# Re-ordered attention front end: LayerNorm and score-weight work moved between the Scalar and Vector engines, residual matmuls issued ahead of the attention product, and warm-up counts retuned

A Trainium2 kernel in raw Bass, reviewed for correctness before it was run.

## The reference

~~~python
import numpy as np
import jax
import jax.numpy as jnp
def _softmax(x, axis=-1):
    return jax.nn.softmax(x, axis=axis)
def _gelu(x):
    return jax.nn.gelu(x, approximate=True)
def _silu(x):
    return jax.nn.silu(x)
def _sigmoid(x):
    return jax.nn.sigmoid(x)
def _layernorm(x, axis=-1, eps=1e-05):
    m = jnp.mean(x, axis=axis, keepdims=True)
    v = jnp.var(x, axis=axis, keepdims=True)
    return (x - m) / jnp.sqrt(v + eps)
def _scatter_add(tgt, idx, src, axis=0):
    return tgt.at[idx].add(src)
def _segment_sum(src, seg, n):
    return jax.ops.segment_sum(src, seg, n)
kernel_name = 'mk_xattn_ffn_d1_seqx_r8_6cf414'
def setup_inputs(seed: int=0):
    np.random.seed(seed)
    _w = jnp.asarray
    def _rec_inputs():
        import jax
        import jax.numpy as jnp
        _rk = jax.random.key(seed)
        x = 7.22e-05 + 1 * jax.random.normal(jax.random.fold_in(_rk, 1), (2, 512, 128), jnp.float32)
        _lenS = 512 - jax.random.randint(jax.random.fold_in(_rk, 7), (2,), 0, max(1, 512 // 4) + 1, jnp.int32)
        _lenS2 = 77 - jax.random.randint(jax.random.fold_in(_rk, 8), (2,), 0, max(1, 77 // 4) + 1, jnp.int32)
        _ctx_1024P = jax.random.normal(jax.random.fold_in(_rk, 11), (2, 16, 128), jnp.float32)
        _ctx_1024c = jax.random.dirichlet(jax.random.fold_in(_rk, 511), 0.3 * jnp.ones((16,), jnp.float32), (2, 77))
        _ctx_1024t = jnp.einsum('bsk,bkd->bsd', _ctx_1024c, _ctx_1024P)
        _ctx_1024t = _ctx_1024t * jax.lax.rsqrt(jnp.mean(jnp.square(_ctx_1024t)) + 1e-12) * 0.953939
        ctx_1024 = 4.13588e-05 + 0.999923 * (_ctx_1024t + 0.3 * jax.random.normal(jax.random.fold_in(_rk, 611), (2, 77, 128), jnp.float32))
        return (x, ctx_1024)
    x, ctx_1024 = _rec_inputs()
    def _L0_xattn_setup():
        import jax, jax.numpy as jnp
        import numpy as np
        D = 128
        B, SQ, SKV = (4, 256, 256)
        key = jax.random.key(seed)
        ks = jax.random.split(key, 8)
        s = 1.0 / np.sqrt(D)
        return {'x': jax.random.normal(ks[0], (B, SQ, D), jnp.float32), 'context': jax.random.normal(ks[1], (B, SKV, D), jnp.float32), 'Wq': jax.random.uniform(ks[2], (D, D), jnp.float32, -s, s), 'bq': jnp.zeros((D,), jnp.float32), 'Wk': jax.random.uniform(ks[3], (D, D), jnp.float32, -s, s), 'bk': jnp.zeros((D,), jnp.float32), 'Wv': jax.random.uniform(ks[4], (D, D), jnp.float32, -s, s), 'bv': jnp.zeros((D,), jnp.float32)}
    _L0_xattn_all = _L0_xattn_setup()
    _L0_xattn_in = {k: v for k, v in _L0_xattn_all.items() if k in ('Wq', 'bq', 'Wk', 'bk', 'Wv', 'bv')}
    del _L0_xattn_all
    def _L0_ffn_setup():
        import jax, jax.numpy as jnp
        import numpy as np
        B, S, D, E, K = (4, 256, 128, 8, 2)
        H = 4 * D
        key = jax.random.key(seed)
        ks = jax.random.split(key, 4)
        sc = lambda n: 1.0 / np.sqrt(n)
        return {'x': jax.random.normal(ks[0], (B, S, D), jnp.float32), 'gate_w': jax.random.normal(ks[1], (D, E), jnp.float32) * sc(D), 'gate_b': jnp.zeros((E,), jnp.float32), 'w1': jax.random.normal(ks[2], (E, D, H), jnp.float32) * sc(D), 'b1': jnp.zeros((E, H), jnp.float32), 'w2': jax.random.normal(ks[3], (E, H, D), jnp.float32) * sc(H), 'b2': jnp.zeros((E, D), jnp.float32)}
    _L0_ffn_all = _L0_ffn_setup()
    _L0_ffn_in = {k: v for k, v in _L0_ffn_all.items() if k in ('gate_w', 'gate_b', 'w1', 'b1', 'w2', 'b2')}
    del _L0_ffn_all
    return {'x': x, 'ctx_1024': ctx_1024, 'L0_xattn_Wq': _L0_xattn_in['Wq'], 'L0_xattn_bq': _L0_xattn_in['bq'], 'L0_xattn_Wk': _L0_xattn_in['Wk'], 'L0_xattn_bk': _L0_xattn_in['bk'], 'L0_xattn_Wv': _L0_xattn_in['Wv'], 'L0_xattn_bv': _L0_xattn_in['bv'], 'L0_ffn_gate_w': _L0_ffn_in['gate_w'], 'L0_ffn_gate_b': _L0_ffn_in['gate_b'], 'L0_ffn_w1': _L0_ffn_in['w1'], 'L0_ffn_b1': _L0_ffn_in['b1'], 'L0_ffn_w2': _L0_ffn_in['w2'], 'L0_ffn_b2': _L0_ffn_in['b2']}
def reference(x, ctx_1024, L0_xattn_Wq, L0_xattn_bq, L0_xattn_Wk, L0_xattn_bk, L0_xattn_Wv, L0_xattn_bv, L0_ffn_gate_w, L0_ffn_gate_b, L0_ffn_w1, L0_ffn_b1, L0_ffn_w2, L0_ffn_b2):
    import jax
    import jax.numpy as jnp
    def _L0_xattn_ref(x, context, Wq, bq, Wk, bk, Wv, bv):
        import jax, jax.numpy as jnp
        import numpy as np
        D = 128
        B, SQ, SKV = (4, 256, 256)
        Q = x @ Wq + bq
        K = context @ Wk + bk
        V = context @ Wv + bv
        scale = 1.0 / np.sqrt(D).astype(np.float32)
        scores = jnp.einsum('bqd,bkd->bqk', Q, K) * scale
        attn = jax.nn.softmax(scores, axis=-1)
        out = jnp.einsum('bqk,bkd->bqd', attn, V)
        return out
    def _L0_ffn_ref(x, gate_w, gate_b, w1, b1, w2, b2):
        import jax, jax.numpy as jnp
        import numpy as np
        B, S, D, E, K = (4, 256, 128, 8, 2)
        H = 4 * D
        Bx, Sx, Dx = x.shape
        n_exp = w1.shape[0]
        logits = jnp.einsum('bsd,de->bse', x, gate_w) + gate_b
        scores = jax.nn.softmax(logits, axis=-1)
        topk_s, topk_i = jax.lax.top_k(scores, K)
        onehot = jax.nn.one_hot(topk_i, n_exp, dtype=scores.dtype)
        dispatch = jnp.einsum('bske,bsk->bse', onehot, topk_s)
        xf = x.reshape(-1, Dx)
        wf = dispatch.reshape(-1, n_exp)
        out = jnp.zeros_like(xf)
        for i in range(n_exp):
            wi = wf[:, i:i + 1]
            h = jax.nn.relu(xf * wi @ w1[i] + b1[i])
            y = h @ w2[i] + b2[i]
            out = jnp.where(wi > 0, y, out)
        return out.reshape(Bx, Sx, Dx)
    x = x + _L0_xattn_ref(_layernorm(x, axis=-1), ctx_1024, L0_xattn_Wq, L0_xattn_bq, L0_xattn_Wk, L0_xattn_bk, L0_xattn_Wv, L0_xattn_bv)
    x = x + _L0_ffn_ref(_layernorm(x, axis=-1), L0_ffn_gate_w, L0_ffn_gate_b, L0_ffn_w1, L0_ffn_b1, L0_ffn_w2, L0_ffn_b2)
    return x
_drawn_inputs = setup_inputs
def setup_inputs(seed=0):
    import zlib
    import numpy as np
    out = dict(_drawn_inputs(seed))
    spreads = {'L0_xattn_bq': (0.0, 0.312),
     'L0_xattn_bk': (0.0, 0.8),
     'L0_xattn_bv': (0.0, 0.1),
     'L0_ffn_gate_b': (0.0, 0.1),
     'L0_ffn_b1': (0.0, 0.1),
     'L0_ffn_b2': (0.0, 0.1)}
    factors = {}
    for name, (base, spread) in spreads.items():
        noise = np.random.default_rng([zlib.crc32(name.encode()), seed]).standard_normal(out[name].shape)
        drawn = base * np.exp(spread * noise) if base else spread * noise
        out[name] = jnp.asarray(drawn.astype(out[name].dtype))
    for name, factor in factors.items():
        out[name] = (out[name] * factor).astype(out[name].dtype)
    return out
~~~

## The kernel before

This version passed the check below.

Parts that the change does not touch are left out, as marked.

~~~python
from contextlib import ExitStack
import concourse.bass as bass
from concourse import mybir
F32 = mybir.dt.float32
BF16 = mybir.dt.bfloat16
F16 = mybir.dt.float16
U32 = mybir.dt.uint32
I32 = mybir.dt.int32
ALU = mybir.AluOpType
ACT = mybir.ActivationFunctionType
AX_X = mybir.AxisListType.X
P = 128
EPS = 1e-5
LOG_TINY = -87.33654
BIG = 4096.0
def xattn_moe_kernel(nc, x, ctx_in, Wq, bq, Wk, bk, Wv, bv, gate_w, gate_b, w1, b1, w2, b2, out):
    B, SQ, D = x.shape
    SKV = ctx_in.shape[1]
    E, _, H = w1.shape
    N = B * SQ
    I = SQ // P
    T = B * I
    S = E - 1
    J = S + T
    C = H // P
    SCALE = 1.0 / float(D) ** 0.5
    EXT = D + E
    ROW = EXT + 2
    RING = 4
    NB2 = E * D // P
    assert D == P and H == C * P and SKV <= P and B == 2 and E == 8 and T == S + 1
    rows_dram = nc.dram_tensor("token_rows", [N, ROW], F32).ap()
    b2_dram = nc.dram_tensor("b2_parts", [3, E * D], BF16).ap()
    with ExitStack() as ctx:
        def sb(name, shape, dt=F32):
            return ctx.enter_context(nc.sbuf_tensor(name, shape, dt))
        def sem(name):
            return ctx.enter_context(nc.semaphore(name))
        bank = [ctx.enter_context(nc.psum_tensor(f"bank{i}", [P, 512], F32)) for i in range(8)]
# ... lines 40 to 107 left out
        y_sb = sb("y_sb", [P, J, D])
        x_loaded = [sem(f"x_loaded{b}") for b in range(B)]
        ctx_loaded, wq_loaded, wk_loaded, wv_loaded = (sem(n) for n in (
            "ctx_loaded", "wq_loaded", "wk_loaded", "wv_loaded"))
# ... lines 112 to 116 left out
        ident_ready, consts_ready, centre_ready, ones_bf_ready, ones_row_ready, warm_ready = (sem(n) for n in (
            "ident_ready", "consts_ready", "centre_ready", "ones_bf_ready", "ones_row_ready", "warm_ready"))
        ctxT_ps, wqT_ps, kT_ps, sw_ps, vT_ps, v_ps, gwc_ps = (sem(n) for n in (
            "ctxT_ps", "wqT_ps", "kT_ps", "sw_ps", "vT_ps", "v_ps", "gwc_ps"))
        ctxT_ready, wqT_ready, kT_ready, gwc_ready, score_w_ready, vT_ready, v_ready = (sem(n) for n in (
            "ctxT_ready", "wqT_ready", "kT_ready", "gwc_ready", "score_w_ready", "vT_ready", "v_ready"))
        var_ready, rstd_ready, shift_ready = sem("var_ready"), sem("rstd_ready"), sem("shift_ready")
        act_xn_ready, dve_xn_ready, xT_ps, xT_ready = sem("act_xn_ready"), sem("dve_xn_ready"), sem("xT_ps"), sem("xT_ready")
        s_ps, max_ready, p_ready, pT_ps, pT_ready = (sem(n) for n in (
            "s_ps", "max_ready", "p_ready", "pT_ps", "pT_ready"))
        pn_ready, x1_ps, stats_ready = sem("pn_ready"), sem("x1_ps"), sem("stats_ready")
        xg_ready, x1_ready, zd_ready, ez_ready = (sem(n) for n in ("xg_ready", "x1_ready", "zd_ready", "ez_ready"))
        pick_ready, weight_ready, esum_ready = sem("pick_ready"), sem("weight_ready"), sem("esum_ready")
        lo_ready, pool_hot_ready, means_ready = sem("lo_ready"), sem("pool_hot_ready"), sem("means_ready")
# ... lines 131 to 139 left out
        act_h_ps, act_h_ready, dve_h_ps, dve_h_ready = (sem(n) for n in (
            "act_h_ps", "act_h_ready", "dve_h_ps", "dve_h_ready"))
        x_dram = x.rearrange("b (p i) d -> b p i d", i=I)
        rows_store = rows_dram.rearrange("(b p i) c -> b p i c", b=B, i=I)
        out_dram = out.rearrange("b s d -> (b s) d")
        s_bank, pT_bank, xT_bank = [bank[0], bank[1]], [bank[2], bank[3]], [bank[6], bank[7]]
        def s_tile(b, i, n=SKV + E):
            return s_bank[b][:, i * (SKV + E):i * (SKV + E) + n]
        def x1_tile(b, i):
            return bank[4 + 2 * b + i // 2][:, (i % 2) * EXT:(i % 2 + 1) * EXT]
        def w1_of(j, c):
            return (w1_sb[:, j] if j < S else w1_more[:, j - S])[:, c * P:(c + 1) * P]
        def w2_of(j, c):
            return w2_sb[:, j, c, :] if j < S else w2_more[:, j - S, c, :]
        def b1_of(j, c):
            return b1T[:, j + 1, c:c + 1] if j < S else b1_more[:, j - S, c:c + 1]
        def b2_of(j):
            return b2_rows[:, (j + 1) * D:(j + 2) * D] if j < S else b2_more[:, j - S, :]
        xsT_bank = [bank[6], bank[0]]
        act_h_bank, dve_h_bank = [bank[4], bank[2]], [bank[5], bank[3]]
        y_bank = [bank[7], bank[1]]
        HALF = C // 2
        POOL_HOT = 3
        WARM = [24, 9, 4, 4, 10, 4, 4, 60, 30, 40, 4]
        def is_a_tile(eng, tiles, j):
            return eng.If(tiles > j)
        block = ctx.enter_context(nc.Block())
        @block.sync
        def _(sp):
            sp.dma_start(x_sb[:, 0, :, 0:D], x_dram[0]).then_inc(x_loaded[0], 16)
            sp.dma_start(ctx_sb[:, :, :], ctx_in.rearrange("b s d -> s b d")).then_inc(ctx_loaded, 16)
            sp.dma_start(wq_sb[:, :], Wq).then_inc(wq_loaded, 16)
            sp.dma_start(bq_sb[:, :], bq.rearrange("(d a) -> d a", a=1)).then_inc(bq_loaded, 16)
            sp.dma_start(x_sb[:, 1, :, 0:D], x_dram[1]).then_inc(x_loaded[1], 16)
            sp.dma_start(wv_sb[:, :], Wv).then_inc(wv_loaded, 16)
            sp.dma_start(bv_col[:, :], bv.rearrange("(d a) -> d a", a=1)).then_inc(bv_col_loaded, 16)
            sp.dma_start(bv_sb[:, :], bv.rearrange("(a d) -> a d", a=1)).then_inc(wv_loaded, 16)
            sp.dma_start(gb_sb[:, :], gate_b.rearrange("(a e) -> a e", a=1).to_broadcast([P, E])).then_inc(gate_loaded, 16)
            sp.dma_start(b2_sb[:, :], b2.rearrange("e d -> (e d)").rearrange("(p f) -> p f", p=P)).then_inc(b2_loaded, 16)
            sp.dma_start(b1_sb[:, :], b1.rearrange("e (c q) -> (e c) q", q=P)).then_inc(b1_loaded, 16)
            for lo_e, hi_e in ((1, E // 2), (E // 2, E)):
                sp.dma_start(w1_sb[:, lo_e - 1:hi_e - 1], w1[lo_e:hi_e].rearrange("e d h -> d e h")).then_inc(experts_loaded, 16)
                for e in range(lo_e, hi_e):
                    sp.dma_start(w2_sb[:, e - 1], w2[e].rearrange("(c p) d -> p c d", p=P)).then_inc(experts_loaded, 16)
            sp.wait_ge(parts_ready, 1)
            sp.dma_start(b2_dram.rearrange("j (p f) -> p j f", p=P), part[:, :, :]).then_inc(b2_stored, 16)
            sp.wait_ge(b2_stored, 16)
            sp.dma_start(b2_rows[:, :], b2_dram).then_inc(b2_ready, 16)
            for b in range(B):
                sp.wait_ge(x1_ready, 2 * (b + 1))
                sp.dma_start(rows_store[b][:, :, 0:EXT], rows[:, b, :, 0:EXT]).then_inc(rows_stored, 16)
            sp.wait_ge(means_ready, B)
# ... lines 192 to 216 left out
        def _(pool):
            made = [0]
            def step(ins):
                made[0] += 1
                ins.then_inc(pool_chain, 1)
            step(pool.memset(ident[:, :], 0.0))
            pool.memset(ones_bf[:, :], 1.0).then_inc(ones_bf_ready, 1)
            pool.wait_ge(pool_chain, 1)
            pool.affine_select(out=ident[:, :], in_=ident[:, :], compare_op=ALU.not_equal, fill=1.0, base=0,
                               pattern=[[-1, P]], channel_multiplier=1).then_inc(ident_ready, 1)
            step(pool.memset(centre[:, :], -1.0 / D))
# ... lines 228 to 240 left out
            for b in range(B):
                inverse_root(varp, rstd, b, b + 1)
            pool.affine_select(out=before[:, :], in_=before[:, :], compare_op=ALU.is_gt, fill=0.0, base=0,
                               pattern=[[1, P]], channel_multiplier=-1)
            pool.memset(minus_e[:, :], -1.0)
            pool.memset(ntile[:, 0:1], 0.0)
            pool.memset(chosen[:, T, :], 0.0)
            for tensor, pattern, base, scale in ((lo_iota, [[1, P]], 0, 0), (e_iota, [[1, E]], 0, 0), (j_iota, [[1, J]], 0, 0),
                                                 (j_less_e, [[1, T], [-1, E]], S - 1, 0), (thr, [[P, T]], P, 0),
                                                 (token, [[SQ, B], [1, I]], 0, I)):
                at = tensor[:, :, :] if tensor is j_less_e else tensor[:, :]
                last = pool.iota(at, pattern=pattern, base=base, channel_multiplier=scale,
                                 allow_small_or_imprecise_dtypes=True)
            last.then_inc(consts_ready, 1)
            pool.wait_ge(b2_loaded, 16)
# ... lines 256 to 266 left out
            pool.wait_ge(weight_ready, 1)
            step(pool.tensor_tensor(weighted[:, :], weight[:, :], rstd2[:, :], ALU.mult))
            pool.wait_ge(pool_chain, made[0])
            pool.wait_ge(esum_ready, 1)
            pool.tensor_tensor(rows[:, :, :, EXT + 1], weighted[:, :].rearrange("p (b i) -> p b i", b=B),
                               inv_esum[:, :].rearrange("p (b i) -> p b i", b=B), ALU.mult).then_inc(rows_ready, 1)
            pool.wait_ge(lo_ready, 1)
            for t in range(T - POOL_HOT, T):
                ins = pool.tensor_scalar(lo_hot[:, t, :], lo_iota[:, :], lo[:, t:t + 1], None, ALU.is_equal)
            ins.then_inc(pool_hot_ready, 1)
            def gather(j):
                pool.indirect_dma_start(gat[:, j, :], None, rows_dram,
                                        bass.IndirectOffsetOnAxis(src_row[:, j:j + 1], 0)).then_inc(gathered[j % RING], 16)
            def scatter(j):
                pool.wait_ge(y_ready, j + 1)
                pool.indirect_dma_start(out_dram, bass.IndirectOffsetOnAxis(dst_row[:, j:j + 1], 0), y_sb[:, j, :], None,
                                        bounds_check=N - 1, oob_is_err=False).then_inc(
                                            y_stored if j < T else late_stored[j - T], 16)
            pool.wait_ge(rows_stored, 32 * B)
            pool.wait_ge(src_ready, 1)
# ... lines 287 to 294 left out
            for j in range(J):
# ... lines 296 to 301 left out
                if j < T:
                    scatter(j)
                else:
                    with pool.If(tiles > j):
                        scatter(j)
        @block.scalar
        def _(act):
            act.wait_ge(warm_ready, 1)
            act.activation(warm[:, :], warm[:, :], ACT.Exp)
            act.dma_start(wk_sb[:, :], Wk).then_inc(wk_loaded, 16)
            act.dma_start(bk_sb[:, :], bk.rearrange("(d a) -> d a", a=1)).then_inc(bk_loaded, 16)
            act.dma_start(gw_sb[:, :], gate_w).then_inc(gw_loaded, 16)
            act.wait_ge(ctxT_ps, 1)
            act.copy(ctxT[:, :, :], bank[0][:, 0:B * SKV].rearrange("p (b s) -> p b s", b=B)).then_inc(ctxT_ready, 1)
            act.wait_ge(kT_ps, 1)
            act.wait_ge(bk_loaded, 16)
            act.activation(kT[:, :, :], bank[2][:, 0:B * SKV].rearrange("p (b s) -> p b s", b=B), ACT.Identity,
                           bias=bk_sb[:, 0:1]).then_inc(kT_ready, 1)
            def normalize(b):
                act.wait_ge(x_loaded[b], 16)
                act.wait_ge(shift_ready, b + 1)
                for t in range(b * I, b * I + I // 2):
                    act.activation(xn[:, b, t - b * I], x_sb[:, b, t - b * I, 0:D], ACT.Identity, bias=shift[:, t:t + 1],
                                   scale=rstd[:, t:t + 1]).then_inc(act_xn_ready, 1)
            normalize(0)
            act.wait_ge(xT_ps, 1)
            act.copy(xT[:, 0], xT_bank[0][:, :].rearrange("p (i q) -> p i q", i=I)).then_inc(xT_ready, 1)
            normalize(1)
            act.wait_ge(vT_ps, 1)
            act.wait_ge(bv_col_loaded, 16)
            act.activation(vT[:, :, :], bank[2][:, 0:B * SKV].rearrange("p (b s) -> p b s", b=B), ACT.Identity,
                           bias=bv_col[:, 0:1]).then_inc(vT_ready, 1)
            for b in range(B):
                act.wait_ge(max_ready, b + 1)
                for i in range(I):
                    act.activation(p_sb[:, b, i], s_tile(b, i, SKV), ACT.Exp, bias=nsmax[:, b, i:i + 1], scale=SCALE,
                                   accum_out=ssum[:, b, i:i + 1]).then_inc(p_ready, 1)
            act.wait_ge(pT_ps, 2)
            act.wait_ge(pT_ready, 1)
            act.copy(pT[:, 1], pT_bank[1][0:SKV, :].rearrange("p (i q) -> p i q", i=I)).then_inc(pT_ready, 1)
            for k in range(2 * B):
                act.wait_ge(stats_ready, k + 1)
                act.copy(rows[:, k // 2, k % 2 * 2:k % 2 * 2 + 2, 0:EXT],
                         bank[4 + k][:, 0:2 * EXT].rearrange("p (i d) -> p i d", i=2)).then_inc(x1_ready, 1)
            act.wait_ge(zd_ready, 1)
            act.activation(ez[:, :, :], zd[:, :, :], ACT.Exp).then_inc(ez_ready, 1)
            def copy_xsT(j):
                act.wait_ge(xsT_ps, j + 1)
                act.copy(xsT[:, j % 2], xsT_bank[j % 2][:, 0:P]).then_inc(xsT_ready, 1)
            def relu_half(j):
                if j >= S:
                    act.wait_ge(more_loaded[j - S], 64)
                act.wait_ge(act_h_ps, j + 1)
                for c in range(HALF):
                    act.activation(hT[:, j % 2, c], act_h_bank[j % 2][:, c * P:(c + 1) * P], ACT.Relu,
                                   bias=b1_of(j, c)).then_inc(act_h_ready, 1)
            act.wait_ge(table_ready, 1)
            tiles = act.value_load(table[0:1, T:T + 1], min_val=T, max_val=J)
            def step_and_next(j):
# ... lines 361 to 363 left out
                elif j + 1 < J:
# ... lines 365 to 368 left out
                    with act.Else():
                        relu_half(j)
                else:
                    relu_half(j)
            copy_xsT(0)
# ... lines 374 to 376 left out
        def _(dve):
            made = [0]
            def step(ins):
                made[0] += 1
                ins.then_inc(dve_chain, 1)
                return made[0]
            def settled(at=None):
                dve.wait_ge(dve_chain, made[0] if at is None else at)
            def over_e(a, n=E):
                return a.unsqueeze(2).to_broadcast([a.shape[0], a.shape[1], n])
            def over_t(a, n=T):
                return a.unsqueeze(1).to_broadcast([a.shape[0], n, a.shape[1]])
            def variance(src, b, stats, mv, varp):
                for i in range(I):
                    last = step(dve.bn_stats(stats[:, b * I + i, :], src(i)))
                for i in range(I):
                    settled(last - I + 1 + i)
                    step(dve.bn_aggr(mv[:, b * I + i, :], stats[:, b * I + i, :]))
                settled()
                t = slice(b * I, (b + 1) * I)
                dve.tensor_scalar(varp[:, t], mv[:, t, 1], EPS, None, ALU.add).then_inc(var_ready, 1)
            def row_shift(b):
                ts = slice(b * I, (b + 1) * I)
                dve.wait_ge(rstd_ready, b + 1)
                step(dve.tensor_tensor(mean_n[:, ts], mv[:, ts, 0], rstd[:, ts], ALU.mult))
                settled()
                dve.tensor_scalar(shift[:, ts], mean_n[:, ts], -1.0, 1.0, ALU.mult, ALU.add).then_inc(shift_ready, 1)
            def normalize(b):
                for t in range(b * I + I // 2, (b + 1) * I):
                    dve.tensor_scalar(xn[:, b, t - b * I], x_sb[:, b, t - b * I, 0:D], rstd[:, t:t + 1], shift[:, t:t + 1],
                                      ALU.mult, ALU.add).then_inc(dve_xn_ready, 1)
            dve.memset(warm[:, :], 0.0).then_inc(warm_ready, 1)
            dve.wait_ge(x_loaded[0], 16)
            variance(lambda i: x_sb[:, 0, i, 0:D], 0, stats, mv, varp)
            dve.wait_ge(bq_loaded, 16)
            step(dve.tensor_scalar(bq_share[:, :], bq_sb[:, :], 1.0 / D, None, ALU.mult))
            settled()
            dve.wait_ge(wqT_ps, 1)
            dve.tensor_scalar(wqT[:, :], bank[1][:, 0:P], bq_share[:, 0:1], None, ALU.add).then_inc(wqT_ready, 1)
            dve.wait_ge(x_loaded[1], 16)
            variance(lambda i: x_sb[:, 1, i, 0:D], 1, stats, mv, varp)
            row_shift(0)
            dve.wait_ge(shift_ready, 1)
            normalize(0)
            row_shift(1)
            dve.wait_ge(gwc_ps, 1)
            dve.tensor_copy(score_w[:, :, SKV:], over_t(bank[4][:, 0:E], B)).then_inc(gwc_ready, 1)
            dve.wait_ge(sw_ps, 1)
            dve.tensor_copy(score_w[:, :, 0:SKV], bank[3][:, 0:B * SKV].rearrange("p (b s) -> p b s", b=B)).then_inc(
                score_w_ready, 1)
            dve.wait_ge(shift_ready, 2)
            normalize(1)
            step(dve.tensor_tensor(std[:, :], varp[:, :], rstd[:, :], ALU.mult))
            def row_max(b):
                dve.wait_ge(s_ps, b + 1)
                step(dve.tensor_reduce(smax[:, b], s_bank[b][:, 0:I * (SKV + E)].rearrange(
                    "p (i s) -> p i s", i=I)[:, :, 0:SKV], AX_X, ALU.max))
                settled()
                dve.tensor_scalar(nsmax[:, b], smax[:, b], -SCALE, None, ALU.mult).then_inc(max_ready, 1)
            def softmax(b):
                dve.wait_ge(p_ready, I * (b + 1))
                step(dve.reciprocal(sinv[:, b], ssum[:, b]))
                dve.tensor_tensor(x_sb[:, b, :, D:], s_bank[b][:, 0:I * (SKV + E)].rearrange(
                    "p (i s) -> p i s", i=I)[:, :, SKV:], over_e(std[:, b * I:(b + 1) * I]), ALU.mult).then_inc(xg_ready, 1)
                settled()
                dve.tensor_tensor(pn_sb[:, b], p_sb[:, b], over_e(sinv[:, b], SKV), ALU.mult).then_inc(pn_ready, 1)
            row_max(0)
            dve.wait_ge(xT_ps, 2)
            dve.wait_ge(xT_ready, 1)
            dve.tensor_copy(xT[:, 1], xT_bank[1][:, :].rearrange("p (i q) -> p i q", i=I)).then_inc(xT_ready, 1)
            dve.wait_ge(v_ps, 1)
            dve.tensor_copy(v_sb[:, :, :], bank[3][0:SKV, 0:B * EXT].rearrange("p (b d) -> p b d", b=B))
            dve.tensor_copy(b1T[:, :, :], bank[3][:, B * EXT:B * EXT + E * C].rearrange("p (e c) -> p e c", c=C)).then_inc(v_ready, 1)
            softmax(0)
            row_max(1)
            dve.wait_ge(pT_ps, 1)
            dve.tensor_copy(pT[:, 0], pT_bank[0][0:SKV, :].rearrange("p (i q) -> p i q", i=I)).then_inc(pT_ready, 1)
            softmax(1)
            for b in range(B):
                for i in range(I):
                    if i % 2 == 0:
                        dve.wait_ge(x1_ps, 2 * b + i // 2 + 1)
                    ins = dve.bn_stats(stats2[:, b * I + i, :], x1_tile(b, i)[:, 0:D])
                    if i % 2 == 1:
                        ins.then_inc(stats_ready, 1)
                for i in range(I):
                    t = b * I + i
# ... lines 464 to 467 left out
                ts = slice(b * I, (b + 1) * I)
                dve.tensor_scalar(varp2[:, ts], mv2[:, ts, 1], EPS, None, ALU.add).then_inc(var_ready, 1)
                dve.tensor_copy(rows[:, b, :, EXT], mv2[:, ts, 0]).then_inc(means_ready, 1)
            dve.wait_ge(gate_loaded, 16)
            dve.wait_ge(consts_ready, 1)
            for b in range(B):
                dve.wait_ge(x1_ready, 2 * (b + 1))
                dve.wait_ge(rstd_ready, B + b + 1)
                ts = slice(b * I, (b + 1) * I)
                step(dve.tensor_tensor(zr[:, ts, :], rows[:, b, :, D:EXT], over_e(rstd2[:, ts], E), ALU.mult))
                settled()
                step(dve.tensor_tensor(z[:, ts, :], zr[:, ts, :], over_t(gb_sb[:, :], I), ALU.add))
                settled()
                for i in range(I):
# ... lines 482 to 488 left out
            step(dve.scalar_tensor_tensor(out=second[:, :], in0=zd[:, :, 1], scalar=LOG_TINY, in1=top_at[:, :, 1],
                                          op0=ALU.is_gt, op1=ALU.mult))
            settled()
            dve.tensor_tensor(pick[:, :], second[:, :], top_at[:, :, 0], ALU.max).then_inc(pick_ready, 1)
            dve.wait_ge(pick_ready, 1)
            dve.tensor_tensor(chosen[:, 0:T, :], over_t(e_iota[:, :]), over_e(pick[:, :]),
                              ALU.is_equal).then_inc(chosen_ready, 1)
            step(dve.tensor_scalar(own_tile[:, :], pick[:, :], -1.0, None, ALU.add))
            first_at = step(dve.tensor_tensor(first_best[:, :], second[:, :], top_at[:, :, 0], ALU.is_le))
            dve.wait_ge(ez_ready, 1)
            esum_at = step(dve.tensor_reduce(esum[:, :], ez[:, :, :], AX_X, ALU.add))
            settled(first_at)
            dve.tensor_tensor(weight[:, :], first_best[:, :], ez[:, :, 1], ALU.max).then_inc(weight_ready, 1)
# ... lines 502 to 504 left out
            dve.wait_ge(rank_ps, 1)
            step(dve.tensor_tensor(cmp8[:, :, :], over_e(rank[:, T, :], T), over_t(thr[:, :], E), ALU.is_gt))
            step(dve.tensor_tensor(r3[:, :, :], rank[:, 0:T, :], chosen[:, 0:T, :], ALU.mult))
            settled(made[0] - 1)
            step(dve.tensor_reduce(ntile[:, 1:], cmp8[:, :, :], AX_X, ALU.add))
            settled(made[0] - 1)
            with nc.allow_low_precision("ranks are whole numbers below 2**24"):
                step(dve.tensor_reduce(rtok[:, :], r3[:, :, :], AX_X, ALU.add))
            settled(made[0] - 1)
            step(dve.tensor_tensor_scan(first[:, :], minus_e[:, :], ntile[:, :], float(E), ALU.add, ALU.add))
            settled(made[0] - 1)
            dve.tensor_single_scalar(lo[:, :], rtok[:, :], P - 1, ALU.bitwise_and).then_inc(lo_ready, 1)
# ... lines 517 to 521 left out
            for t in range(T - POOL_HOT):
# ... lines 523 to 531 left out
                if t == 4:
                    settled(moved_at)
                    tile_at = step(dve.tensor_tensor(tile_of[:, :], from_own[:, :], moved[:, :], ALU.add))
                step(dve.tensor_scalar(lo_hot[:, t, :], lo_iota[:, :], lo[:, t:t + 1], None, ALU.is_equal))
            settled(tile_at)
            step(dve.tensor_tensor(hit[:, :, 1, :], over_e(tile_of[:, :], J), over_t(j_iota[:, :]), ALU.is_equal))
            settled()
            dve.tensor_tensor(hit[:, :, 0, :], hit[:, :, 1, :], over_e(token[:, :], J), ALU.mult).then_inc(hot_ready, 1)
            step(dve.tensor_tensor(cmpj[:, :, :], over_t(first[0:1, 1:]), j_less_e[:, :, :], ALU.is_le))
            settled()
            step(dve.tensor_reduce(expert_f[:, :], cmpj[:, :, :], AX_X, ALU.add))
            step(dve.tensor_scalar(table[:, T:T + 1], first[0:1, E:E + 1], float(E), None, ALU.add))
            settled(made[0] - 1)
            dve.tensor_scalar(table[:, 0:T], expert_f[:, :], float(E - 1), None, ALU.min).then_inc(table_ready, 1)
            dve.wait_ge(slot_ps, 1)
            dve.tensor_copy(src_row[:, :], bank[3][:, 0:J]).then_inc(src_ready, 1)
            step(dve.tensor_scalar(emptyv[:, :], bank[3][:, J:2 * J], -BIG, BIG, ALU.mult, ALU.add))
            settled()
            dve.tensor_tensor(dst_row[:, :], emptyv[:, :], bank[3][:, 0:J], ALU.add).then_inc(dst_ready, 1)
            def scale_rows(j):
                dve.wait_ge(gathered[j % RING], 16 * (j // RING + 1))
                dve.tensor_scalar(xs[:, j % 2], gat[:, j, 0:D], gat[:, j, EXT:EXT + 1], gat[:, j, EXT + 1:EXT + 2], ALU.subtract,
                                  ALU.mult).then_inc(xs_ready, 1)
            def relu_half(j):
                if j >= S:
                    dve.wait_ge(more_loaded[j - S], 64)
                dve.wait_ge(dve_h_ps, j + 1)
                for c in range(HALF, C):
                    dve.tensor_scalar(hT[:, j % 2, c], dve_h_bank[j % 2][:, (c - HALF) * P:(c - HALF + 1) * P],
                                      b1_of(j, c), 0.0, ALU.add, ALU.max).then_inc(dve_h_ready, 1)
            def add_residual(j):
                dve.wait_ge(y_ps, j + 1)
                dve.tensor_tensor(y_sb[:, j, :], y_bank[j % 2][:, 0:D], gat[:, j, 0:D], ALU.add).then_inc(y_ready, 1)
            def step_and_next(j):
                if j + 1 < T:
# ... lines 567 to 570 left out
                elif j + 1 < J:
# ... lines 572 to 576 left out
                    with dve.Else():
                        finish(j)
                else:
                    finish(j)
            def finish(j):
# ... lines 582 to 588 left out
                step_and_next(j)
        @block.tensor
        def _(pe):
            def keep_warm(n, to):
                for _ in range(n):
                    pe.matmul(to[:, 0:P], ones_bf[:, :], ones_bf[:, :], start=True, stop=True)
            pe.wait_ge(ones_bf_ready, 1)
            keep_warm(WARM[0], bank[7])
            pe.wait_ge(ident_ready, 1)
            pe.wait_ge(ctx_loaded, 16)
            for b in range(B):
                ins = pe.transpose(bank[0][:, b * SKV:(b + 1) * SKV], ctx_sb[:, b, :], ident[0:SKV, 0:SKV])
            ins.then_inc(ctxT_ps, 1)
            keep_warm(WARM[1], bank[7])
            pe.wait_ge(wk_loaded, 16)
            pe.wait_ge(ctxT_ready, 1)
            ctxT_all = ctxT[:, :, :].rearrange("p b s -> p (b s)")
            pe.matmul(bank[2][:, 0:B * SKV], wk_sb[:, :], ctxT_all, start=True, stop=True).then_inc(kT_ps, 1)
            keep_warm(WARM[2], bank[7])
            pe.wait_ge(centre_ready, 1)
            pe.wait_ge(wq_loaded, 16)
            pe.matmul(bank[1][:, 0:P], wq_sb[:, :], centre[:, :], start=True, stop=True).then_inc(wqT_ps, 1)
            pe.wait_ge(gw_loaded, 16)
            pe.matmul(bank[4][:, 0:E], centre[:, :], gw_sb[:, :], start=True, stop=True).then_inc(gwc_ps, 1)
            keep_warm(WARM[10], bank[7])
            pe.wait_ge(kT_ready, 1)
            pe.wait_ge(wqT_ready, 1)
            pe.matmul(bank[3][:, 0:B * SKV], wqT[:, :], kT[:, :, :].rearrange("p b s -> p (b s)"),
                      start=True, stop=True).then_inc(sw_ps, 1)
            def transpose_x(b):
                for i in range(I):
                    if i < I // 2:
                        pe.wait_ge(act_xn_ready, b * (I // 2) + i + 1)
                    else:
                        pe.wait_ge(dve_xn_ready, b * (I - I // 2) + i - I // 2 + 1)
                    ins = pe.transpose(xT_bank[b][:, i * P:(i + 1) * P], xn[:, b, i], ident[:, :])
                ins.then_inc(xT_ps, 1)
            def scores(b):
                pe.wait_ge(xT_ready, b + 1)
                for i in range(I):
                    ins = pe.matmul(s_tile(b, i), xT[:, b, i], score_w[:, b], start=True, stop=True)
                ins.then_inc(s_ps, 1)
            transpose_x(0)
            pe.wait_ge(wv_loaded, 32)
            pe.matmul(bank[2][:, 0:B * SKV], wv_sb[:, :], ctxT_all, start=True, stop=True).then_inc(vT_ps, 1)
            pe.wait_ge(gwc_ready, 1)
            pe.wait_ge(score_w_ready, 1)
            keep_warm(WARM[3], bank[7])
            scores(0)
            transpose_x(1)
            pe.wait_ge(ones_row_ready, 1)
            for b in range(B):
                o = bank[3][0:SKV, b * EXT:b * EXT + D]
                pe.matmul(o, ctxT[:, b, :], wv_sb[:, :], start=True, stop=False)
                pe.matmul(o, ones_row[:, 0:SKV], bv_sb[:, :], start=False, stop=True)
            pe.wait_ge(b1_loaded, 16)
            pe.transpose(bank[3][:, B * EXT:B * EXT + E * C], b1_sb[:, :], ident[0:E * C, 0:E * C])
            pe.wait_ge(vT_ready, 1)
            for b in range(B):
                ins = pe.matmul(bank[3][0:SKV, b * EXT + D:(b + 1) * EXT], vT[:, b, :], score_w[:, b, SKV:],
                                start=True, stop=True)
            ins.then_inc(v_ps, 1)
            scores(1)
            def transpose_p(b):
                pe.wait_ge(pn_ready, b + 1)
                for i in range(I):
                    ins = pe.transpose(pT_bank[b][0:SKV, i * P:(i + 1) * P], pn_sb[:, b, i], ident[:, :])
                ins.then_inc(pT_ps, 1)
            def attend(b):
                pe.wait_ge(pT_ready, b + 1)
                for i in range(I):
                    pe.matmul(x1_tile(b, i), ident[:, :], x_sb[:, b, i, :], start=True, stop=False)
                    ins = pe.matmul(x1_tile(b, i), pT[:, b, i], v_sb[:, b], start=False, stop=True)
                    if i % 2 == 1:
                        ins.then_inc(x1_ps, 1)
            keep_warm(WARM[4], xT_bank[0])
            transpose_p(0)
            pe.wait_ge(v_ready, 1)
            pe.wait_ge(xg_ready, 1)
            keep_warm(WARM[5], xT_bank[0])
            attend(0)
            transpose_p(1)
            pe.wait_ge(xg_ready, 2)
            keep_warm(WARM[6], bank[2])
            attend(1)
            keep_warm(WARM[7], bank[2])
            pe.wait_ge(consts_ready, 1)
            pe.wait_ge(chosen_ready, 1)
            rank = bank[2][:, 0:(T + 1) * E]
            pe.matmul(rank, ones_bf[0:1, :], skip0[:, :, :].rearrange("a t e -> a (t e)"), start=True, stop=False,
                      skip_group_check=True)
            for t in range(T):
                pe.matmul(rank[:, (t + 1) * E:], ones_bf[:, :],
                          chosen[:, t, :].unsqueeze(1).to_broadcast([P, T - t, E]),
                          start=False, stop=False, skip_group_check=True)
            pe.matmul(rank, before[:, :], chosen[:, :, :].rearrange("p t e -> p (t e)"), start=False, stop=True,
                      skip_group_check=True).then_inc(rank_ps, 1)
            keep_warm(WARM[8], bank[0])
            pe.wait_ge(hot_ready, 1)
            pe.wait_ge(pool_hot_ready, 1)
            for t in range(T):
                ins = pe.matmul(bank[3][:, 0:2 * J], lo_hot[:, t, :], hit[:, t].rearrange("p a j -> p (a j)"),
                                start=t == 0, stop=t == T - 1)
            ins.then_inc(slot_ps, 1)
            def turn_x(j):
                pe.wait_ge(xs_ready, j + 1)
                pe.transpose(xsT_bank[j % 2][:, 0:P], xs[:, j % 2], ident[:, :]).then_inc(xsT_ps, 1)
            def layer1(j):
                if j >= S:
                    pe.wait_ge(more_loaded[j - S], 64)
                pe.wait_ge(xsT_ready, j + 1)
                for c in range(C):
                    to, at, done = ((act_h_bank, c, act_h_ps) if c < HALF else (dve_h_bank, c - HALF, dve_h_ps))
                    ins = pe.matmul(to[j % 2][:, at * P:(at + 1) * P], w1_of(j, c), xsT[:, j % 2], start=True, stop=True)
                    if c in (HALF - 1, C - 1):
                        ins.then_inc(done, 1)
            def layer2(j):
                if j >= 2:
                    pe.wait_ge(y_ready, j - 1)
                for c in range(C):
                    if c < HALF:
                        pe.wait_ge(act_h_ready, HALF * j + c + 1)
                    else:
                        pe.wait_ge(dve_h_ready, (C - HALF) * j + c - HALF + 1)
                    pe.matmul(y_bank[j % 2][:, 0:D], hT[:, j % 2, c], w2_of(j, c), start=c == 0, stop=False)
                pe.matmul(y_bank[j % 2][:, 0:D], ones_bf[0:3, :], b2_of(j), start=False, stop=True).then_inc(y_ps, 1)
            def step_and_next(j):
                layer1(j)
# ... lines 717 to 720 left out
                elif j + 1 < J:
# ... lines 722 to 725 left out
                    with pe.Else():
                        layer2(j - 1)
                        layer2(j)
                else:
                    layer2(j - 1)
                    layer2(j)
# ... lines 732 to 734 left out
            tiles = pe.value_load(table[0:1, T:T + 1], min_val=T, max_val=J)
            keep_warm(WARM[9], bank[0])
            turn_x(0)
            for j in range(T):
                step_and_next(j)
_INS = ['x', 'ctx_1024', 'L0_xattn_Wq', 'L0_xattn_bq', 'L0_xattn_Wk', 'L0_xattn_bk', 'L0_xattn_Wv', 'L0_xattn_bv',
        'L0_ffn_gate_w', 'L0_ffn_gate_b', 'L0_ffn_w1', 'L0_ffn_b1', 'L0_ffn_w2', 'L0_ffn_b2']
def kernel(**inputs):
# ... lines 743 to 748 left out
    for name in _INS:
        a = _np.ascontiguousarray(inputs[name])
        arrays[f"in_{name}"] = a
        args.append(nc.dram_tensor(f"in_{name}", a.shape, _mybir.dt.from_np(a.dtype), kind="ExternalInput").ap())
    shape = inputs['x'].shape
    args.append(nc.dram_tensor("out_0", shape, _mybir.dt.float32, kind="ExternalOutput").ap())
# ... lines 755 to 758 left out
~~~

## The change

The change shortens the critical path from the first load of x to the residual sum x1. Batch 0 is normalized and transposed before the score weights are finished. The Scalar engine takes over the PSUM copy into `score_w`, while the Vector engine normalizes all of batch 1 after the first row maximum. The identity matmuls that put x and its gate columns into the x1 banks move to `add_x(b)`, so they run while the transposed probabilities are copied out of PSUM. Warm-up matmuls are cut where real work now fills the gap.

~~~diff
--- before.py
+++ after.py
@@ -159,19 +159,19 @@
         act_h_bank, dve_h_bank = [bank[4], bank[2]], [bank[5], bank[3]]
         y_bank = [bank[7], bank[1]]
         HALF = C // 2
         POOL_HOT = 3
-        WARM = [24, 9, 4, 4, 10, 4, 4, 60, 30, 40, 4]
+        WARM = [24, 9, 0, 2, 6, 6, 0, 60, 36, 40, 4]
         def is_a_tile(eng, tiles, j):
             return eng.If(tiles > j)
         block = ctx.enter_context(nc.Block())
         @block.sync
         def _(sp):
             sp.dma_start(x_sb[:, 0, :, 0:D], x_dram[0]).then_inc(x_loaded[0], 16)
             sp.dma_start(ctx_sb[:, :, :], ctx_in.rearrange("b s d -> s b d")).then_inc(ctx_loaded, 16)
             sp.dma_start(wq_sb[:, :], Wq).then_inc(wq_loaded, 16)
+            sp.dma_start(x_sb[:, 1, :, 0:D], x_dram[1]).then_inc(x_loaded[1], 16)
             sp.dma_start(bq_sb[:, :], bq.rearrange("(d a) -> d a", a=1)).then_inc(bq_loaded, 16)
-            sp.dma_start(x_sb[:, 1, :, 0:D], x_dram[1]).then_inc(x_loaded[1], 16)
             sp.dma_start(wv_sb[:, :], Wv).then_inc(wv_loaded, 16)
             sp.dma_start(bv_col[:, :], bv.rearrange("(d a) -> d a", a=1)).then_inc(bv_col_loaded, 16)
             sp.dma_start(bv_sb[:, :], bv.rearrange("(a d) -> a d", a=1)).then_inc(wv_loaded, 16)
             sp.dma_start(gb_sb[:, :], gate_b.rearrange("(a e) -> a e", a=1).to_broadcast([P, E])).then_inc(gate_loaded, 16)
@@ -316,18 +316,18 @@
             act.wait_ge(kT_ps, 1)
             act.wait_ge(bk_loaded, 16)
             act.activation(kT[:, :, :], bank[2][:, 0:B * SKV].rearrange("p (b s) -> p b s", b=B), ACT.Identity,
                            bias=bk_sb[:, 0:1]).then_inc(kT_ready, 1)
-            def normalize(b):
-                act.wait_ge(x_loaded[b], 16)
-                act.wait_ge(shift_ready, b + 1)
-                for t in range(b * I, b * I + I // 2):
-                    act.activation(xn[:, b, t - b * I], x_sb[:, b, t - b * I, 0:D], ACT.Identity, bias=shift[:, t:t + 1],
-                                   scale=rstd[:, t:t + 1]).then_inc(act_xn_ready, 1)
-            normalize(0)
+            act.wait_ge(x_loaded[0], 16)
+            act.wait_ge(shift_ready, 1)
+            for i in range(I // 2):
+                act.activation(xn[:, 0, i], x_sb[:, 0, i, 0:D], ACT.Identity, bias=shift[:, i:i + 1],
+                               scale=rstd[:, i:i + 1]).then_inc(act_xn_ready, 1)
             act.wait_ge(xT_ps, 1)
             act.copy(xT[:, 0], xT_bank[0][:, :].rearrange("p (i q) -> p i q", i=I)).then_inc(xT_ready, 1)
-            normalize(1)
+            act.wait_ge(sw_ps, 1)
+            act.copy(score_w[:, :, 0:SKV], bank[3][:, 0:B * SKV].rearrange("p (b s) -> p b s", b=B)).then_inc(
+                score_w_ready, 1)
             act.wait_ge(vT_ps, 1)
             act.wait_ge(bv_col_loaded, 16)
             act.activation(vT[:, :, :], bank[2][:, 0:B * SKV].rearrange("p (b s) -> p b s", b=B), ACT.Identity,
                            bias=bv_col[:, 0:1]).then_inc(vT_ready, 1)
@@ -400,33 +400,29 @@
                 dve.wait_ge(rstd_ready, b + 1)
                 step(dve.tensor_tensor(mean_n[:, ts], mv[:, ts, 0], rstd[:, ts], ALU.mult))
                 settled()
                 dve.tensor_scalar(shift[:, ts], mean_n[:, ts], -1.0, 1.0, ALU.mult, ALU.add).then_inc(shift_ready, 1)
-            def normalize(b):
-                for t in range(b * I + I // 2, (b + 1) * I):
-                    dve.tensor_scalar(xn[:, b, t - b * I], x_sb[:, b, t - b * I, 0:D], rstd[:, t:t + 1], shift[:, t:t + 1],
-                                      ALU.mult, ALU.add).then_inc(dve_xn_ready, 1)
+            def normalize(t):
+                dve.tensor_scalar(xn[:, t // I, t % I], x_sb[:, t // I, t % I, 0:D], rstd[:, t:t + 1], shift[:, t:t + 1],
+                                  ALU.mult, ALU.add).then_inc(dve_xn_ready, 1)
             dve.memset(warm[:, :], 0.0).then_inc(warm_ready, 1)
             dve.wait_ge(x_loaded[0], 16)
             variance(lambda i: x_sb[:, 0, i, 0:D], 0, stats, mv, varp)
+            row_shift(0)
+            dve.wait_ge(shift_ready, 1)
+            for t in range(I // 2, I):
+                normalize(t)
             dve.wait_ge(bq_loaded, 16)
             step(dve.tensor_scalar(bq_share[:, :], bq_sb[:, :], 1.0 / D, None, ALU.mult))
             settled()
             dve.wait_ge(wqT_ps, 1)
             dve.tensor_scalar(wqT[:, :], bank[1][:, 0:P], bq_share[:, 0:1], None, ALU.add).then_inc(wqT_ready, 1)
+            dve.wait_ge(gwc_ps, 1)
+            dve.tensor_copy(score_w[:, :, SKV:], over_t(bank[4][:, 0:E], B)).then_inc(gwc_ready, 1)
             dve.wait_ge(x_loaded[1], 16)
             variance(lambda i: x_sb[:, 1, i, 0:D], 1, stats, mv, varp)
-            row_shift(0)
-            dve.wait_ge(shift_ready, 1)
-            normalize(0)
             row_shift(1)
-            dve.wait_ge(gwc_ps, 1)
-            dve.tensor_copy(score_w[:, :, SKV:], over_t(bank[4][:, 0:E], B)).then_inc(gwc_ready, 1)
-            dve.wait_ge(sw_ps, 1)
-            dve.tensor_copy(score_w[:, :, 0:SKV], bank[3][:, 0:B * SKV].rearrange("p (b s) -> p b s", b=B)).then_inc(
-                score_w_ready, 1)
             dve.wait_ge(shift_ready, 2)
-            normalize(1)
             step(dve.tensor_tensor(std[:, :], varp[:, :], rstd[:, :], ALU.mult))
             def row_max(b):
                 dve.wait_ge(s_ps, b + 1)
                 step(dve.tensor_reduce(smax[:, b], s_bank[b][:, 0:I * (SKV + E)].rearrange(
@@ -440,8 +436,10 @@
                     "p (i s) -> p i s", i=I)[:, :, SKV:], over_e(std[:, b * I:(b + 1) * I]), ALU.mult).then_inc(xg_ready, 1)
                 settled()
                 dve.tensor_tensor(pn_sb[:, b], p_sb[:, b], over_e(sinv[:, b], SKV), ALU.mult).then_inc(pn_ready, 1)
             row_max(0)
+            for t in range(I, T):
+                normalize(t)
             dve.wait_ge(xT_ps, 2)
             dve.wait_ge(xT_ready, 1)
             dve.tensor_copy(xT[:, 1], xT_bank[1][:, :].rearrange("p (i q) -> p i q", i=I)).then_inc(xT_ready, 1)
             dve.wait_ge(v_ps, 1)
@@ -603,33 +601,33 @@
             pe.wait_ge(wk_loaded, 16)
             pe.wait_ge(ctxT_ready, 1)
             ctxT_all = ctxT[:, :, :].rearrange("p b s -> p (b s)")
             pe.matmul(bank[2][:, 0:B * SKV], wk_sb[:, :], ctxT_all, start=True, stop=True).then_inc(kT_ps, 1)
-            keep_warm(WARM[2], bank[7])
             pe.wait_ge(centre_ready, 1)
             pe.wait_ge(wq_loaded, 16)
             pe.matmul(bank[1][:, 0:P], wq_sb[:, :], centre[:, :], start=True, stop=True).then_inc(wqT_ps, 1)
             pe.wait_ge(gw_loaded, 16)
             pe.matmul(bank[4][:, 0:E], centre[:, :], gw_sb[:, :], start=True, stop=True).then_inc(gwc_ps, 1)
+            def transpose_x(b):
+                for i in range(I):
+                    t = b * I + i
+                    if t < I // 2:
+                        pe.wait_ge(act_xn_ready, t + 1)
+                    else:
+                        pe.wait_ge(dve_xn_ready, t - I // 2 + 1)
+                    ins = pe.transpose(xT_bank[b][:, i * P:(i + 1) * P], xn[:, b, i], ident[:, :])
+                ins.then_inc(xT_ps, 1)
             keep_warm(WARM[10], bank[7])
+            transpose_x(0)
             pe.wait_ge(kT_ready, 1)
             pe.wait_ge(wqT_ready, 1)
             pe.matmul(bank[3][:, 0:B * SKV], wqT[:, :], kT[:, :, :].rearrange("p b s -> p (b s)"),
                       start=True, stop=True).then_inc(sw_ps, 1)
-            def transpose_x(b):
-                for i in range(I):
-                    if i < I // 2:
-                        pe.wait_ge(act_xn_ready, b * (I // 2) + i + 1)
-                    else:
-                        pe.wait_ge(dve_xn_ready, b * (I - I // 2) + i - I // 2 + 1)
-                    ins = pe.transpose(xT_bank[b][:, i * P:(i + 1) * P], xn[:, b, i], ident[:, :])
-                ins.then_inc(xT_ps, 1)
             def scores(b):
                 pe.wait_ge(xT_ready, b + 1)
                 for i in range(I):
                     ins = pe.matmul(s_tile(b, i), xT[:, b, i], score_w[:, b], start=True, stop=True)
                 ins.then_inc(s_ps, 1)
-            transpose_x(0)
             pe.wait_ge(wv_loaded, 32)
             pe.matmul(bank[2][:, 0:B * SKV], wv_sb[:, :], ctxT_all, start=True, stop=True).then_inc(vT_ps, 1)
             pe.wait_ge(gwc_ready, 1)
             pe.wait_ge(score_w_ready, 1)
@@ -653,24 +651,26 @@
                 pe.wait_ge(pn_ready, b + 1)
                 for i in range(I):
                     ins = pe.transpose(pT_bank[b][0:SKV, i * P:(i + 1) * P], pn_sb[:, b, i], ident[:, :])
                 ins.then_inc(pT_ps, 1)
+            def add_x(b):
+                pe.wait_ge(xg_ready, b + 1)
+                for i in range(I):
+                    pe.matmul(x1_tile(b, i), ident[:, :], x_sb[:, b, i, :], start=True, stop=False, skip_group_check=True)
             def attend(b):
                 pe.wait_ge(pT_ready, b + 1)
                 for i in range(I):
-                    pe.matmul(x1_tile(b, i), ident[:, :], x_sb[:, b, i, :], start=True, stop=False)
-                    ins = pe.matmul(x1_tile(b, i), pT[:, b, i], v_sb[:, b], start=False, stop=True)
+                    ins = pe.matmul(x1_tile(b, i), pT[:, b, i], v_sb[:, b], start=False, stop=True, skip_group_check=True)
                     if i % 2 == 1:
                         ins.then_inc(x1_ps, 1)
             keep_warm(WARM[4], xT_bank[0])
             transpose_p(0)
+            add_x(0)
             pe.wait_ge(v_ready, 1)
-            pe.wait_ge(xg_ready, 1)
-            keep_warm(WARM[5], xT_bank[0])
             attend(0)
+            keep_warm(WARM[5], bank[6])
             transpose_p(1)
-            pe.wait_ge(xg_ready, 2)
-            keep_warm(WARM[6], bank[2])
+            add_x(1)
             attend(1)
             keep_warm(WARM[7], bank[2])
             pe.wait_ge(consts_ready, 1)
             pe.wait_ge(chosen_ready, 1)
~~~

## The check

The check is the build for the chip, then a run in the instruction-level simulator with its race detector on. The run must end, and the outputs must be finite and agree with the reference within bounds. The ways it can end:

A. it passes
B. a data race: two accesses to the same memory (SBUF, PSUM or DRAM) that nothing orders, a PSUM bank conflict among them
C. a semaphore race: a wait that different increments can meet, or an increment or clear that is not ordered with a wait and can change what the wait sees
D. deadlock or hang: instructions wait on each other for ever, whether the build finds the cycle, the simulator stops, or the run times out
E. NaN or inf turns up in an output or on the way
F. wrong values: finite, but they differ from the reference by more than the check allows
G. a read of memory that was never written or still holds another tile's data, or an access out of bounds
H. the build refuses the kernel: no space, an operand or instruction that the hardware rules do not allow, or a check of the builder such as low-precision accumulation
I. the chip stops the program with an error

## The review, before the run

**Accumulation groups in the x1 banks (least trust).** `x1_tile(b, i)` is `bank[4 + 2 * b + i // 2][:, (i % 2) * EXT:(i % 2 + 1) * EXT]` with EXT = 136. Tiles i = 0 and 1 therefore share one bank (272 fp32, 1088 of 2048 bytes) and all four quadrants. Tiles 2 and 3 share the next bank.

Before, each tile's start and stop matmuls were adjacent, so a group closed before its neighbour opened. Now `add_x` issues every `start=True, stop=False` matmul first, and `attend` issues every `start=False` matmul later.

Trace of bank 4:
- `add_x` i=0 clears the bank's bits, writes columns 0–135 and sets their bits.
- `add_x` i=1 also has `start=True`. It clears the bits of the whole bank, columns 0–135 included, then sets 136–271. The data of tile 0 stays but its bits are clear.
- `attend` i=0 with `start=False` finds clear bits and overwrites. Tile 0 becomes `pT.T @ v_sb` alone; x and its gate columns are lost.
- `attend` i=1 finds set bits and adds correctly.

The Trainium skill's PSUM page states this: a start clears the written bits over the 2 KiB bank × written quadrants, and two open groups in one such region cannot both use it. Banks 5, 6 and 7 behave alike.

Tokens are laid out `(p i)`, so every token with i = 0 or 2 loses its residual: 512 of 1024. x has unit spread, so the errors are of order one. LayerNorm statistics and routing for those rows are wrong too. Everything stays finite.

`skip_group_check=True` on both matmuls silences the group check without changing the bits. The `rank` code uses that flag safely because it has only one start, covering the whole region. Here a start on even i only would be correct: odd tiles would find clear bits and overwrite.

**Transpose counts: safe.** PE waits `act_xn_ready` 1, 2 and `dve_xn_ready` 1..6. The Scalar engine gives 2. The Vector engine gives 2 (t = 2, 3), then 4 (t = 4..7).

**Deadlock: none found.**
- `transpose_x(0)` needs only `shift_ready` 1, which DVE now produces before waiting on `wqT_ps`. Pool's first inverse root needs only `var_ready` 1.
- `wqT_ps` and `gwc_ps` are issued before PE blocks on any xn.
- The Scalar engine waits `sw_ps` after copying `xT[:, 0]`. PE reaches that matmul after `kT_ready` and `wqT_ready`, both already reachable.
- `row_max(0)` needs `scores(0)`, which does not need batch 1. `transpose_x(1)` follows `scores(0)`, so placing `normalize(4..7)` after `row_max(0)` closes no cycle.

**`score_w`: safe.** ACT writes columns 0:SKV and DVE writes SKV: on disjoint bytes. PE waits both `gwc_ready` and `score_w_ready`. `rows` already has the same interleaved-writer pattern.

**Bank reuse: safe.**
- Bank 3: ACT's read of sw precedes the v matmuls through `score_w_ready`.
- Bank 2: kT is read before the vT write through `kT_ready`, and vT before `transpose_p(0)` through `vT_ready`.
- Bank 4: gwc is read before `add_x(0)` through `gwc_ready`.
- Banks 6 and 7: both xT copies finish before `scores(1)` via `xT_ready` 2, hence before the warm-ups and `add_x(1)`.

**Operands of `add_x`: safe.** `xg_ready` b+1 covers the gate columns. The x load is ordered through DVE's earlier `x_loaded` wait.

**Semaphores: safe.** `score_w_ready` has one incrementer per run. The second `xT_ready` increment still follows a wait for the first. `x1_ps` still rises after both tiles of a bank, to 4 in all.

**Same-engine DVE hazards: safe.** `row_shift(1)` waits `rstd_ready` 2, and `shift_ready` 2 is awaited before batch 1 is normalized. `std` is covered by the `settled()` in `row_max(0)`.

**DMA order: safe.** Swapping bq and x[1] leaves separate semaphores.

Chances: A 6%, B 3%, C 1%, D 2%, E 1%, F 84%, G 1%, H 2%, I 0%.
Forecast: F.

## The result

The version gave wrong values.

~~~text
output 0 (2, 512, 128): relative error 6.871e-01 (under 2e-2 is asked for); farthest at (1, 476, 117): 0.9522484540939331 for -3.7211596965789795
~~~

## The repair

A later version passed the same check. Against the failing version:

~~~diff
--- before.py
+++ after.py
@@ -649,19 +649,20 @@
             scores(1)
             def transpose_p(b):
                 pe.wait_ge(pn_ready, b + 1)
                 for i in range(I):
                     ins = pe.transpose(pT_bank[b][0:SKV, i * P:(i + 1) * P], pn_sb[:, b, i], ident[:, :])
                 ins.then_inc(pT_ps, 1)
             def add_x(b):
                 pe.wait_ge(xg_ready, b + 1)
                 for i in range(I):
-                    pe.matmul(x1_tile(b, i), ident[:, :], x_sb[:, b, i, :], start=True, stop=False, skip_group_check=True)
+                    pe.matmul(x1_tile(b, i), ident[:, :], x_sb[:, b, i, :], start=i % 2 == 0, stop=False,
+                              skip_group_check=True)
             def attend(b):
                 pe.wait_ge(pT_ready, b + 1)
                 for i in range(I):
                     ins = pe.matmul(x1_tile(b, i), pT[:, b, i], v_sb[:, b], start=False, stop=True, skip_group_check=True)
                     if i % 2 == 1:
                         ins.then_inc(x1_ps, 1)
             keep_warm(WARM[4], xT_bank[0])
             transpose_p(0)
             add_x(0)
~~~

## Why

The fault is in the split of `attend` into `add_x` and `attend`. `x1_tile(b, i)` is `bank[4 + 2 * b + i // 2][:, (i % 2) * EXT:(i % 2 + 1) * EXT]`, with EXT = 128 + 8 = 136. Tiles i = 0 and i = 1 share one bank, at columns 0–135 and 136–271. Tiles i = 2 and i = 3 share the next bank. All 128 partitions are written, so all four quadrants are shared too.

A matmul with `start=True` clears the written bits of the whole bank over the quadrants it writes, and leaves the data. In the old `attend` this did no harm, because each tile's `start=True` matmul was followed at once by its `start=False, stop=True` matmul. Tile 0's sum was complete before tile 1's start cleared its bits.

In the failing version the order on the tensor engine, for one bank, is:

1. `add_x`, i = 0, start: bits of the bank cleared; columns 0–135 hold x and the gate columns, bits set.
2. `add_x`, i = 1, start: bits of the bank cleared again, tile 0's included; columns 136–271 written, bits set.
3. `attend`, i = 0, no start: bits of columns 0–135 are clear, so the attention product overwrites the residual.
4. `attend`, i = 1, no start: bits are set, so it adds as intended.

The same happens for i = 2 and 3, and for both batches. Tiles with even i lose x and the gate columns. Since `x_dram` is `x.rearrange("b (p i) d -> b p i d", i=I)` with I = 4, those tiles hold 512 of the 1024 tokens. Their LayerNorm statistics, gate logits and residual then follow from the wrong x1.

The message agrees. The farthest element is at (1, 476, 117), and 476 = 4 · 119 + 0, so that token lies in tile i = 0 of batch 1. Every number is finite, because the overwritten result is an ordinary attention output. `skip_group_check=True` stands on both matmuls, and the check did not refuse the interleaved groups.

The repair changes one argument, `start=i % 2 == 0`. Now, of the two tiles in a bank, only the even one, whose matmul `add_x` issues first there, clears the bits. The odd tile's matmul finds its own columns clear and overwrites them, which sets their bits and leaves the even tile's bits alone. Both `attend` matmuls then find set bits and add. Nothing else writes these banks between `add_x(b)` and `attend(b)`. `keep_warm(WARM[5], bank[6])` does write bank 6, but it comes before `add_x(1)`, whose start clears the bits again.

This is a cure: the sums themselves become right, and the bound on the outputs was not relaxed. The `skip_group_check=True` flags stay and are not part of the cure. The warm-up counts, the moved `score_w` copy, the new order of `normalize` and the swapped loads are the same in the failing and the passing version, so none of them caused the failure.

The 6.871e-01 was not derived from the arithmetic. How much of it comes from the lost residual and how much from tokens routed to other experts is not settled, and the output for tokens with odd i is not printed.

## On a chip

Wrong numbers of the same kind are to be expected on a trn2 chip, with no error raised. This rests on the Trainium skill's PSUM page, which reports as measured that a second start in the same bank and quadrants makes the first group's next matmul without a start overwrite its partial sum; the kernel itself was not run on a chip here.

## The review in hindsight

The review was right in both cause and letter. The deciding step was to put numbers on `x1_tile`: two 136-column tiles fit in one bank, so the two `start=True` matmuls of `add_x` fall in the same bank and quadrants. It then followed the bits through four matmuls, and that showed tile 0 overwritten and tile 1 correct.

It treated `skip_group_check=True` as a silenced check and not as evidence of safety. It set that use against the `rank` code, which has a single start. Its remark that "a start on even i only would be correct" is the repair that later passed. Its prediction that tokens with i = 0 or 2 go wrong agrees with token 476, which has i = 0.

The places it closed as safe (semaphore counts, bank reuse, the order of engines) are unchanged in the version that passed.

## What to carry to other kernels

When matmuls of several accumulation groups are reordered so that all the starts come first, work out which groups share a PSUM bank and quadrants. Disjoint columns are not enough, because a start clears the written bits of the whole bank in those quadrants. One way is to give the start to the first matmul issued in that region alone and let the other groups begin on clear bits in their own columns. Then check that this first matmul writes every quadrant the other groups write, that the groups' columns are disjoint, and that no other matmul has set bits in a group's columns before that group begins. A flag that skips the group check obliges the reader to trace those bits by hand.
